# A change to a kernel

A Trainium2 kernel in Tile. Each change is traced through the code before it is run; then its result is given, and at the end why.

## The reference

~~~python
import numpy as np
import jax
import jax.numpy as jnp
def _softmax(x, axis=-1):
    return jax.nn.softmax(x, axis=axis)
def _gelu(x):
    return jax.nn.gelu(x, approximate=True)
def _silu(x):
    return jax.nn.silu(x)
def _sigmoid(x):
    return jax.nn.sigmoid(x)
def _layernorm(x, axis=-1, eps=1e-05):
    m = jnp.mean(x, axis=axis, keepdims=True)
    v = jnp.var(x, axis=axis, keepdims=True)
    return (x - m) / jnp.sqrt(v + eps)
def _scatter_add(tgt, idx, src, axis=0):
    return tgt.at[idx].add(src)
def _segment_sum(src, seg, n):
    return jax.ops.segment_sum(src, seg, n)
kernel_name = 'mk_prb_d1_jaxref_r4_b26716'
def setup_inputs(seed: int=0):
    np.random.seed(seed)
    _w = jnp.asarray
    def _L0_attn_setup():
        import jax, jax.numpy as jnp
        import numpy as np
        import math
        D_MODEL = 512
        NUM_HEADS = 16
        HEAD_DIM = D_MODEL // NUM_HEADS
        key = jax.random.key(seed)
        k_x, k_wqkv, k_bqkv, k_wo, k_bo = jax.random.split(key, 5)
        B, S = (2, 512)
        scale = 1.0 / math.sqrt(D_MODEL)
        return {'x': jax.random.normal(k_x, (B, S, D_MODEL), dtype=jnp.float32), 'w_qkv': jax.random.normal(k_wqkv, (3 * D_MODEL, D_MODEL), dtype=jnp.float32) * scale, 'b_qkv': jax.random.normal(k_bqkv, (3 * D_MODEL,), dtype=jnp.float32) * 0.01, 'w_out': jax.random.normal(k_wo, (D_MODEL, D_MODEL), dtype=jnp.float32) * scale, 'b_out': jax.random.normal(k_bo, (D_MODEL,), dtype=jnp.float32) * 0.01}
    _L0_attn_in = _L0_attn_setup()
    def _L0_ffn_setup():
        import jax, jax.numpy as jnp
        import numpy as np
        HIDDEN = 512
        INTER = 1408
        B, S = (2, 512)
        def _ternary(key, shape):
            return jax.random.randint(key, shape, -1, 2).astype(jnp.float32)
        key = jax.random.key(seed)
        ks = jax.random.split(key, 7)
        x = jax.random.normal(ks[0], (B, S, HIDDEN), dtype=jnp.float32)
        gate_w = _ternary(ks[1], (INTER, HIDDEN))
        up_w = _ternary(ks[2], (INTER, HIDDEN))
        down_w = _ternary(ks[3], (HIDDEN, INTER))
        gate_s = jax.random.uniform(ks[4], (INTER,), minval=0.01, maxval=0.1, dtype=jnp.float32)
        up_s = jax.random.uniform(ks[5], (INTER,), minval=0.01, maxval=0.1, dtype=jnp.float32)
        down_s = jax.random.uniform(ks[6], (HIDDEN,), minval=0.01, maxval=0.1, dtype=jnp.float32)
        return {'x': x, 'gate_w': gate_w, 'up_w': up_w, 'down_w': down_w, 'gate_s': gate_s, 'up_s': up_s, 'down_s': down_s}
    _L0_ffn_in = _L0_ffn_setup()
    _d = {'L0_attn_x': _L0_attn_in['x'], 'L0_attn_w_qkv': _L0_attn_in['w_qkv'], 'L0_attn_b_qkv': _L0_attn_in['b_qkv'], 'L0_attn_w_out': _L0_attn_in['w_out'], 'L0_attn_b_out': _L0_attn_in['b_out'], 'L0_ffn_gate_w': _L0_ffn_in['gate_w'], 'L0_ffn_up_w': _L0_ffn_in['up_w'], 'L0_ffn_down_w': _L0_ffn_in['down_w'], 'L0_ffn_gate_s': _L0_ffn_in['gate_s'], 'L0_ffn_up_s': _L0_ffn_in['up_s'], 'L0_ffn_down_s': _L0_ffn_in['down_s']}
    _x0 = _d['L0_attn_x']
    _d['L0_attn_x'] = jax.random.normal(jax.random.fold_in(jax.random.key(seed), 1), (16, 512, 512), dtype=_x0.dtype)
    del _x0
    return _d
def reference(L0_attn_x, L0_attn_w_qkv, L0_attn_b_qkv, L0_attn_w_out, L0_attn_b_out, L0_ffn_gate_w, L0_ffn_up_w, L0_ffn_down_w, L0_ffn_gate_s, L0_ffn_up_s, L0_ffn_down_s):
    def _L0_attn_ref(x, w_qkv, b_qkv, w_out, b_out):
        import jax, jax.numpy as jnp
        import numpy as np
        import math
        D_MODEL = 512
        NUM_HEADS = 16
        HEAD_DIM = D_MODEL // NUM_HEADS
        B, S, D = x.shape
        H, Hd = (NUM_HEADS, HEAD_DIM)
        qkv = jnp.einsum('bsd,ed->bse', x, w_qkv) + b_qkv
        qkv = qkv.reshape(B, S, 3, H, Hd)
        q = jnp.transpose(qkv[:, :, 0], (0, 2, 1, 3))
        k = jnp.transpose(qkv[:, :, 1], (0, 2, 1, 3))
        v = jnp.transpose(qkv[:, :, 2], (0, 2, 1, 3))
        scores = jnp.einsum('bhqd,bhkd->bhqk', q, k) / math.sqrt(Hd)
        causal = jnp.triu(jnp.full((S, S), -jnp.inf, dtype=scores.dtype), k=1)
        scores = scores + causal[None, None]
        attn = jax.nn.softmax(scores, axis=-1)
        out = jnp.einsum('bhqk,bhkd->bhqd', attn, v)
        out = jnp.transpose(out, (0, 2, 1, 3)).reshape(B, S, D)
        return jnp.einsum('bsd,ed->bse', out, w_out) + b_out
    def _L0_ffn_ref(x, gate_w, up_w, down_w, gate_s, up_s, down_s):
        import jax, jax.numpy as jnp
        import numpy as np
        HIDDEN = 512
        INTER = 1408
        B, S = (2, 512)
        def _ternary(key, shape):
            return jax.random.randint(key, shape, -1, 2).astype(jnp.float32)
        b, s, h = x.shape
        xf = x.reshape(b * s, h)
        g = jnp.einsum('th,ih->ti', xf, gate_w) * gate_s
        u = jnp.einsum('th,ih->ti', xf, up_w) * up_s
        hdn = jax.nn.silu(g) * u
        out = jnp.einsum('ti,hi->th', hdn, down_w) * down_s
        return out.reshape(b, s, -1)
    x = L0_attn_x
    xn = _layernorm(x, axis=-1)
    x = x + _L0_attn_ref(xn, L0_attn_w_qkv, L0_attn_b_qkv, L0_attn_w_out, L0_attn_b_out) + _L0_ffn_ref(xn, L0_ffn_gate_w, L0_ffn_up_w, L0_ffn_down_w, L0_ffn_gate_s, L0_ffn_up_s, L0_ffn_down_s)
    return x
_drawn_inputs = setup_inputs
def setup_inputs(seed=0):
    import zlib
    import numpy as np
    out = dict(_drawn_inputs(seed))
    spreads = {}
    factors = {'L0_attn_b_qkv': 8.0, 'L0_attn_b_out': 8.0}
    for name, (base, spread) in spreads.items():
        noise = np.random.default_rng([zlib.crc32(name.encode()), seed]).standard_normal(out[name].shape)
        drawn = base * np.exp(spread * noise) if base else spread * noise
        out[name] = jnp.asarray(drawn.astype(out[name].dtype))
    for name, factor in factors.items():
        out[name] = (out[name] * factor).astype(out[name].dtype)
    return out
~~~

## The kernel

This version passes the check below.

~~~python
import math
from contextlib import ExitStack
import concourse.bass as bass
import concourse.tile as tile
from concourse import mybir
from concourse.masks import make_identity
from concourse._compat import with_exitstack
F16 = mybir.dt.float16
F32 = mybir.dt.float32
I32 = mybir.dt.int32
AF = mybir.ActivationFunctionType
ALU = mybir.AluOpType
AX = mybir.AxisListType
PSUM = bass.MemoryType.PSUM
NB, S, D = 16, 512, 512
H, HD = 16, 32
I = 1408
P = 128
KC = D // P
IC = I // P
NT = S // P
NG = H // 4
EPS = 1e-5
KROW = 99
def newton_rsqrt(nc, y, v, t):
    yi = y.bitcast(I32)
    nc.vector.tensor_scalar(yi, v.bitcast(I32), 1, None, ALU.logical_shift_right)
    nc.vector.tensor_scalar(yi, yi, -1, 0x5F3759DF, ALU.mult, ALU.add)
    for _ in range(3):
        nc.vector.scalar_tensor_tensor(t, v, -0.5, y, ALU.mult, ALU.mult)
        nc.vector.tensor_tensor(t, t, y, ALU.mult)
        nc.vector.scalar_tensor_tensor(y, t, 1.5, y, ALU.add, ALU.mult)
@with_exitstack
def fast_path(ctx, tc, good, x, wqkvT, bqk, bv, woT, bo, wgT, wuT, wdT, gs, us, dsc, out):
    nc = tc.nc
    pool = lambda name, **kw: ctx.enter_context(tc.tile_pool(name=name, bufs=1, **kw))
    cp = pool("const")
    wk = pool("work")
    pp = pool("psum", space=PSUM)
    def tmp32(name, tag="tmp32", bufs=4):
        return wk.tile([P, 512], F32, tag=tag, name=name, bufs=bufs)
    def tmp16(name):
        return wk.tile([P, 512], F16, tag="tmp16", name=name, bufs=4)
    def mm(name, dt=F32):
        return pp.tile([P, 512], dt, tag="mm", name=name, bufs=3)
    ident = cp.tile([P, P], F32, name="ident")
    make_identity(nc, ident)
    ident16 = cp.tile([P, P], F16, name="ident16")
    nc.vector.tensor_copy(ident16, ident)
    sel = cp.tile([32, 4, P], F16, name="sel")
    sel16 = cp.tile([32, 16], F32, name="sel16")
    nc.vector.tensor_tensor(sel16, ident[0:32, 0:16], ident[0:32, 16:32], ALU.add)
    nc.vector.tensor_copy(
        sel.rearrange("p i (j d) -> p (i j) d", j=4), sel16.unsqueeze(2).to_broadcast([32, 16, 32])
    )
    mask = cp.tile([P, 512], mybir.dt.bfloat16, name="mask")
    nc.gpsimd.memset(mask, 0.0)
    nc.gpsimd.affine_select(
        mask[:, 384:512], mask[:, 384:512], [[-1, P]], ALU.is_ge, -1e30, base=0, channel_multiplier=1
    )
    bqk_c = cp.tile([P, 8], F32, name="bqk_c")
    bv_b = cp.tile([P, 512], F32, name="bv_b")
    bo_b = cp.tile([P, 512], F32, name="bo_b")
    ds_b = cp.tile([P, 512], F32, name="ds_b")
    gt_c = cp.tile([P, IC], F32, name="gt_c")
    gu_c = cp.tile([P, IC], F32, name="gu_c")
    flags = cp.tile([P, 48], F32, name="flags")
    vmin = cp.tile([P, NT], F32, name="vmin")
    nc.gpsimd.memset(vmin, 3e38)
    def absmax(col, src, axis=AX.X):
        nc.vector.tensor_reduce(flags[:, col : col + 1], src, axis, ALU.max, apply_absolute_value=True)
    def small_constants():
        nc.sync.dma_start(bqk_c, bqk)
        nc.sync.dma_start(bv_b, bv.partition_broadcast(P))
        gsus = tmp32("gsus", "r32", 1)
        gs_c, us_c = gsus[:, 0:IC], gsus[:, IC : 2 * IC]
        nc.sync.dma_start(gs_c, gs)
        nc.sync.dma_start(us_c, us)
        nc.sync.dma_start(bo_b, bo.partition_broadcast(P))
        nc.sync.dma_start(ds_b, dsc.partition_broadcast(P))
        nc.vector.tensor_scalar(bqk_c[:, 0:4], bqk_c[:, 0:4], 16.0 / math.sqrt(HD), None, ALU.mult)
        nc.vector.tensor_scalar(bqk_c[:, 4:8], bqk_c[:, 4:8], 8.0, None, ALU.mult)
        nc.vector.tensor_scalar(bv_b, bv_b, 32.0, None, ALU.mult)
        absmax(42, bqk_c[:, 0:4])
        absmax(43, bqk_c[:, 4:8])
        absmax(44, bv_b)
        absmax(45, gs_c)
        absmax(46, us_c)
        nc.vector.tensor_scalar(gt_c, gs_c, 2.0 ** -11, None, ALU.mult)
        nc.vector.scalar_tensor_tensor(gu_c, gs_c, 2.0 ** -17, us_c, ALU.mult, ALU.mult)
    NS = 2
    QSt = [cp.tile([P, 4, 512], F16, name=f"QS{n}") for n in range(NS)]
    KSt = [cp.tile([P, 4, 512], F16, name=f"KS{n}") for n in range(NS)]
    for n in range(NS):
        nc.gpsimd.memset(KSt[n][96:99], 2.0 ** -9)
        nc.gpsimd.memset(KSt[n][96:98], 4.0)
        nc.gpsimd.memset(KSt[n][96:97], 8192.0)
    wq_h = cp.tile([P, KC, 3 * D], F16, name="wq_h")
    wq_l = cp.tile([P, KC, 3 * D], F16, name="wq_l")
    wo_h = cp.tile([P, KC, D], F16, name="wo_h")
    wo_l = cp.tile([P, KC, D], F16, name="wo_l")
    wg = cp.tile([P, KC, I], F16, name="wg")
    wu = cp.tile([P, KC, I], F16, name="wu")
    wd = cp.tile([P, IC, D], F16, name="wd")
    stage_tags = (["tmp32"] * 4 + ["y"] * 4 + ["p32"] * 3 + ["xr"]) * 2
    stage_bufs = dict(tmp32=4, y=4, p32=3, xr=1)
    def load_split(src, h, l, name, tag):
        t = tmp32(name, tag, stage_bufs[tag])
        nc.sync.dma_start(t, src)
        nc.scalar.mul(h, t, 256.0)
        nc.vector.scalar_tensor_tensor(l, t, 256.0, h, ALU.mult, ALU.subtract)
    def load_wqkv(part):
        cols = slice(part * 512, part * 512 + 512)
        for kc in range(KC):
            load_split(
                wqkvT[kc * P : (kc + 1) * P, cols], wq_h[:, kc, cols], wq_l[:, kc, cols], f"wq_{part}_{kc}",
                stage_tags.pop(0),
            )
    def load_wo(kc):
        load_split(woT[kc * P : (kc + 1) * P, :], wo_h[:, kc, :], wo_l[:, kc, :], f"wo_{kc}", "y")
    def load_gu(c0):
        c1 = min(c0 + 512, I)
        for dst, src in ((wg, wgT), (wu, wuT)):
            nc.gpsimd.dma_start(dst[:, :, c0:c1], src[:, c0:c1].rearrange("(k p) f -> p k f", p=P))
    def load_wd(i0, i1):
        nc.gpsimd.dma_start(
            wd[:, i0:i1, :], wdT[i0 * P : i1 * P, :].rearrange("(k p) f -> p k f", p=P)
        )
    events = []
    def at(when, fn, *a):
        events.append((when, len(events), fn, a))
    def late(fn, *a):
        with tc.issue_after(last["rowmax"].ins):
            fn(*a)
    class Fill:
        def __init__(self):
            self.items, self.total = [], 0.0
        def pe(self, dur, fn, *a):
            self.items.append((dur, fn, a))
            self.total += dur
        def after(self, lag, fn, *a):
            self.items.append((None, fn, a, lag))
        def place(self, t0, length):
            t, k = t0, length / max(self.total, 1e-9)
            for it in self.items:
                if it[0] is None:
                    at(t + it[3], it[1], *it[2])
                else:
                    at(t, it[1], *it[2])
                    t += it[0] * k
    def mm_group(f, ps, ops, piece=4):
        n = len(ops)
        def run(k0, k1):
            for k in range(k0, k1):
                l, r = ops[k]()
                nc.tensor.matmul(ps(), l, r, start=(k == 0), stop=(k == n - 1))
        for k0 in range(0, n, piece):
            k1 = min(k0 + piece, n)
            f.pe(0.2135 * (k1 - k0), run, k0, k1)
    class Lazy:
        def __init__(self, make):
            self.make, self.t = make, None
        def __call__(self):
            if self.t is None:
                self.t = self.make()
            return self.t
    st = [dict() for _ in range(NB)]
    grp = {}
    last = {}
    def ln_load(b):
        s = st[b]
        s["xs"] = []
        for tb in range(NT):
            xc = wk.tile([P, 512], F32, tag="xc", name=f"xc_{b}_{tb}", bufs=4)
            nc.sync.dma_start(xc, x[b, tb * P : (tb + 1) * P, :])
            s["xs"].append(xc)
        s["mv"] = wk.tile([P, NT, 2], F32, tag="mv", name=f"mv_{b}", bufs=2)
        s["bs"] = wk.tile([P, NT, 6], F32, tag="bs", name=f"bs_{b}", bufs=1)
    def ln_stat(b, tb):
        s = st[b]
        nc.vector.bn_stats(s["bs"][:, tb, :], s["xs"][tb])
        nc.vector.bn_aggr(s["mv"][:, tb, :], s["bs"][:, tb, :])
    def ln_rstd(b):
        s = st[b]
        v, y, t = (wk.tile([P, NT], F32, tag="ln_" + n, name=f"ln_{n}_{b}", bufs=1) for n in "vyt")
        nc.vector.tensor_scalar(v, s["mv"][:, :, 1], EPS, 2.0 ** -20, ALU.add, ALU.mult)
        nc.vector.tensor_tensor(vmin, vmin, s["mv"][:, :, 1], ALU.min)
        newton_rsqrt(nc, y, v, t)
        s["rstd"] = y
    def ln_norm(b, tb):
        s = st[b]
        xc = s["xs"][tb]
        nc.vector.tensor_scalar(
            xc, xc, s["mv"][:, tb, 0:1], s["rstd"][:, tb : tb + 1], ALU.subtract, ALU.mult
        )
    def ln_tr(f, b, kc):
        s = st[b]
        ps = Lazy(lambda: mm(f"lnT_{b}_{kc}"))
        def tr():
            if kc == 0:
                s["xh"] = wk.tile([P, KC, 512], F16, tag="xh", name=f"xh_{b}", bufs=2)
                s["xl"] = wk.tile([P, KC, 512], F16, tag="xl", name=f"xl_{b}", bufs=2)
            for tb in range(NT):
                nc.tensor.transpose(
                    ps()[:, tb * P : (tb + 1) * P], s["xs"][tb][:, kc * P : (kc + 1) * P], ident
                )
        f.pe(0.45, tr)
        f.after(0.3, lambda: nc.scalar.copy(s["xh"][:, kc, :], ps()))
        f.after(1.0, lambda: nc.vector.tensor_tensor(s["xl"][:, kc, :], ps(), s["xh"][:, kc, :], ALU.subtract))
    def qk_proj(f, b, g, which):
        s = st[b]
        off = which * 512 + g * P
        nm = f"{b}_{g}_{which}"
        ps = Lazy(lambda: mm("qk_" + nm))
        t = Lazy(lambda: tmp32("qkt_" + nm))
        h = Lazy(lambda: tmp16("qkh_" + nm))
        l = Lazy(lambda: tmp16("qkl_" + nm))
        mm_group(
            f,
            ps,
            [
                (lambda w=w, xx=xx, kc=kc: (w[:, kc, off : off + P], s[xx][:, kc, :]))
                for w, xx in ((wq_h, "xh"), (wq_h, "xl"), (wq_l, "xh"))
                for kc in range(KC)
            ],
        )
        sc = 2.0 ** -14 / math.sqrt(HD) if which == 0 else 2.0 ** -15
        bias = bqk_c[:, 4 * which + g : 4 * which + g + 1]
        f.after(0.3, lambda: nc.scalar.activation(t(), ps(), AF.Identity, bias=bias, scale=sc))
        f.after(1.2, lambda: nc.vector.tensor_copy(h(), t()))
        f.after(1.8, lambda: nc.gpsimd.tensor_tensor(l(), t(), h(), ALU.subtract))
        s[("qk", g, which)] = (h, l)
    def qk_place(b, g):
        slot = (b * NG + g) % NS
        for which in (0, 1):
            h, l = st[b].pop(("qk", g, which))
            dst = (QSt if which == 0 else KSt)[slot]
            order = (h, h, l) if which == 0 else (h, l, h)
            for r, src in enumerate(order):
                nc.sync.dma_start(dst[32 * r : 32 * r + 32], src())
    def v_proj(f, b, tb):
        s = st[b]
        ps = Lazy(lambda: mm(f"v_{b}_{tb}"))
        t = Lazy(lambda: tmp32(f"vt_{b}_{tb}"))
        if tb == 0:
            s["vh"] = Lazy(lambda: wk.tile([P, NT, 512], F16, tag="vh", name=f"vh_{b}", bufs=2))
            s["vl"] = Lazy(lambda: wk.tile([P, NT, 512], F16, tag="vl", name=f"vl_{b}", bufs=2))
        mm_group(
            f,
            ps,
            [
                (lambda w=w, xx=xx, kc=kc: (s[xx][:, kc, tb * P : (tb + 1) * P], w[:, kc, 1024:1536]))
                for xx, w in (("xh", wq_h), ("xh", wq_l), ("xl", wq_h))
                for kc in range(KC)
            ],
        )
        def cast():
            nc.vector.scalar_tensor_tensor(t(), ps(), 2.0 ** -13, bv_b, ALU.mult, ALU.add)
            nc.vector.tensor_copy(s["vh"]()[:, tb, :], t())
        f.after(0.3, cast)
        f.after(
            1.5, lambda: nc.gpsimd.tensor_tensor(s["vl"]()[:, tb, :], t(), s["vh"]()[:, tb, :], ALU.subtract)
        )
    def s1_step(when, b, g, j, i):
        slot = (b * NG + g) % NS
        c = j * 4 + i
        n = (i + 1) * P
        ps = Lazy(lambda: pp.tile([P, 512], F32, tag="s1", name=f"s1_{b}_{g}_{j}_{i}", bufs=2))
        d = grp[(b, g)]
        def score():
            nc.tensor.matmul(
                ps()[:, :n],
                QSt[slot][0:96, j, i * P : (i + 1) * P],
                KSt[slot][0:96, j, 0:n],
                start=True,
                stop=True,
            )
        def rowmax():
            last["rowmax"] = nc.vector.tensor_tensor_reduce(
                ps()[:, :n], ps()[:, :n], mask[:, 512 - n :], -(2.0 ** -7), 3e38, ALU.add, ALU.min,
                d["negm"]()[:, c : c + 1],
            )
        def rowsum():
            nc.scalar.activation(
                ps()[:, :n], ps()[:, :n], AF.Exp, bias=d["negm"]()[:, c : c + 1], scale=-1.0,
                accum_out=d["den"]()[:, c : c + 1],
            )
        at(when, score)
        at(when + 0.35, rowmax)
        at(when + 0.55 + 0.15 + 0.001 * n, rowsum)
    def s1_fin(when, b, g):
        slot = (b * NG + g) % NS
        d = grp[(b, g)]
        nm = f"{b}_{g}"
        pc = Lazy(lambda: wk.tile([P, 80], F16, tag="pc", name="pc_" + nm, bufs=1))
        ps = Lazy(lambda: pp.tile([P, 512], F16, tag="s2", name="mT_" + nm, bufs=2))
        mT = Lazy(lambda: wk.tile([80, P], F16, tag="mT", name="mTs_" + nm, bufs=2))
        def pieces():
            p, negm, den = pc(), d["negm"](), d["den"]()
            r1 = wk.tile([P, 16], F32, tag="r1", name="r1_" + nm, bufs=1)
            r2 = wk.tile([P, 16], F32, tag="r2", name="r2_" + nm, bufs=1)
            rd = wk.tile([P, 16], F32, tag="rd", name="rd_" + nm, bufs=1)
            nc.vector.tensor_scalar(p[:, 32:48], negm, 2.0 ** -6, None, ALU.mult)
            nc.vector.scalar_tensor_tensor(r1, p[:, 32:48], -64.0, negm, ALU.mult, ALU.add)
            nc.vector.tensor_scalar(p[:, 48:64], r1, 32.0, None, ALU.mult)
            nc.vector.scalar_tensor_tensor(r2, p[:, 48:64], -(2.0 ** -5), r1, ALU.mult, ALU.add)
            nc.vector.tensor_scalar(p[:, 64:80], r2, 2.0 ** 16, None, ALU.mult)
            nc.vector.reciprocal(
                rd.rearrange("p (i j) -> p j i", i=4), den.rearrange("p (j i) -> p j i", i=4)
            )
            nc.vector.tensor_scalar(p[:, 0:16], rd, 512.0, None, ALU.mult)
            nc.vector.scalar_tensor_tensor(p[:, 16:32], rd, 512.0, p[:, 0:16], ALU.mult, ALU.subtract)
        def place():
            nc.vector.tensor_copy(mT(), ps()[:80, :P])
            nc.sync.dma_start(QSt[slot][96:99].rearrange("p j (i c) -> p (j i) c", i=4), mT()[32:80])
            d["rT"] = mT()[0:32]
        at(when, pieces)
        at(when + 1.2, lambda: nc.tensor.transpose(ps()[:80, :P], pc(), ident16))
        at(when + 1.5, place)
    def s2_step(when, b, g, kb, js):
        d = grp[(b, g)]
        slot = (b * NG + g) % NS
        nm = f"{b}_{g}_{kb}_{js[0]}"
        n = S - kb * P
        w = n * len(js)
        ps = Lazy(lambda: pp.tile([P, 512], F32, tag="s2", name="s2_" + nm, bufs=2))
        p32 = Lazy(lambda: tmp32("p_" + nm, "p32", 3))
        ph = Lazy(lambda: wk.tile([P, 512], F16, tag="ph", name="ph_" + nm, bufs=7))
        pl = Lazy(lambda: wk.tile([P, 512], F16, tag="pl", name="pl_" + nm, bufs=7))
        def score():
            for u, j in enumerate(js):
                nc.tensor.matmul(
                    ps()[:, u * n : (u + 1) * n],
                    KSt[slot][0:KROW, j, kb * P : (kb + 1) * P],
                    QSt[slot][0:KROW, j, kb * P : 512],
                    start=True,
                    stop=True,
                )
        def causal():
            dg = p32()[:, :w].rearrange("p (u n) -> p u n", n=n)[:, :, 0:P]
            nc.gpsimd.affine_select(
                dg, dg, [[0, len(js)], [1, P]], ALU.is_ge, 0.0, base=0, channel_multiplier=-1
            )
        at(when, score)
        at(when + 0.35, lambda: nc.scalar.activation(p32()[:, :w], ps()[:, :w], AF.Exp, scale=2.0 ** -7))
        at(when + 0.95, causal)
        at(when + 1.5, lambda: nc.scalar.mul(ph()[:, :w], p32()[:, :w], 2.0 ** 15))
        at(
            when + 2.1,
            lambda: nc.vector.scalar_tensor_tensor(
                pl()[:, :w], p32()[:, :w], 2.0 ** 15, ph()[:, :w], ALU.mult, ALU.subtract
            ),
        )
        for u, j in enumerate(js):
            d[("p", kb, j)] = tuple(
                (lambda z=z, u=u: z()[:, u * n : (u + 1) * n]) for z in (ph, pl)
            )
    def av_step(when, b, g, kb):
        d = grp[(b, g)]
        def run(ps_i, vn, pi):
            for j in range(4):
                f = g * P + j * 32
                nc.tensor.matmul(
                    d["av"]()[j * 32 : (j + 1) * 32, kb * P : 512],
                    st[b][vn]()[:, kb, f : f + 32],
                    d[("p", kb, j)][pi](),
                    start=(kb == 0 and ps_i == 0),
                    stop=(kb == 3 and ps_i == 2),
                    skip_group_check=True,
                )
        for ps_i, (vn, pi) in enumerate((("vh", 0), ("vl", 0), ("vh", 1))):
            at(when + 0.3 * ps_i, run, ps_i, vn, pi)
    def av_fin(when, b, g):
        d = grp[(b, g)]
        nm = f"{b}_{g}"
        R = Lazy(lambda: pp.tile([P, 512], F32, tag="s2", name="R_" + nm, bufs=2))
        r = Lazy(lambda: tmp32("Rs_" + nm, "r32", 1))
        oh = Lazy(lambda: wk.tile([P, 512], F16, tag="oh", name="oh_" + nm, bufs=5))
        ol = Lazy(lambda: wk.tile([P, 512], F16, tag="ol", name="ol_" + nm, bufs=5))
        def spread():
            for i in range(4):
                nc.tensor.matmul(R()[:, i * P : (i + 1) * P], sel[:, i, :], d["rT"], start=True, stop=True)
        at(when - 1.3, spread)
        at(when - 0.9, lambda: nc.scalar.copy(r(), R()))
        at(
            when + 0.3,
            lambda: nc.vector.scalar_tensor_tensor(r(), d["av"](), 2.0 ** -24, r(), ALU.mult, ALU.mult),
        )
        at(when + 1.2, lambda: nc.scalar.copy(oh(), r()))
        at(when + 1.9, lambda: nc.gpsimd.tensor_tensor(ol(), r(), oh(), ALU.subtract))
        st[b][("o", g)] = (oh, ol)
    def ffn_chunk(f, b, ic):
        s = st[b]
        nm = f"{b}_{ic}"
        pg = Lazy(lambda: mm("g_" + nm))
        pu = Lazy(lambda: mm("u_" + nm))
        t = Lazy(lambda: tmp32("ft_" + nm))
        hh = Lazy(lambda: wk.tile([P, 512], F16, tag="hh", name="hh_" + nm, bufs=11))
        hl = Lazy(lambda: wk.tile([P, 512], F16, tag="hl", name="hl_" + nm, bufs=11))
        s[("hd", ic)] = (hh, hl)
        ops = lambda w: [
            (lambda xx=xx, kc=kc: (w[:, kc, ic * P : (ic + 1) * P], s[xx][:, kc, :]))
            for kc in range(KC)
            for xx in ("xh", "xl")
        ]
        mm_group(f, pg, ops(wg))
        f.after(0.3, lambda: nc.scalar.activation(t(), pg(), AF.Tanh, scale=gt_c[:, ic : ic + 1]))
        f.after(1.1, lambda: nc.vector.scalar_tensor_tensor(t(), t(), 1.0, pg(), ALU.add, ALU.mult))
        mm_group(f, pu, ops(wu))
        f.after(
            0.3,
            lambda: nc.vector.scalar_tensor_tensor(t(), pu(), gu_c[:, ic : ic + 1], t(), ALU.mult, ALU.mult),
        )
        f.after(1.2, lambda: nc.scalar.copy(hh(), t()))
        f.after(2.0, lambda: nc.gpsimd.tensor_tensor(hl(), t(), hh(), ALU.subtract))
    def down_tile(f, b, tb):
        s = st[b]
        ps = Lazy(lambda: mm(f"dn_{b}_{tb}"))
        xr = Lazy(lambda: wk.tile([P, 512], F32, tag="xr", name=f"xr_{b}_{tb}", bufs=1))
        y = Lazy(lambda: wk.tile([P, 512], F32, tag="y", name=f"y_{b}_{tb}", bufs=4))
        s[("y", tb)] = y
        f.after(0.0, lambda: nc.sync.dma_start(xr(), x[b, tb * P : (tb + 1) * P, :]))
        f.after(2.5, lambda: nc.gpsimd.tensor_tensor(xr(), xr(), bo_b, ALU.add))
        mm_group(
            f,
            ps,
            [
                (lambda ic=ic, u=u: (s[("hd", ic)][u]()[:, tb * P : (tb + 1) * P], wd[:, ic, :]))
                for ic in range(IC)
                for u in range(2)
            ],
        )
        f.after(
            0.3, lambda: nc.vector.scalar_tensor_tensor(y(), ps(), 2.0 ** -4, ds_b, ALU.mult, ALU.mult)
        )
        f.after(1.1, lambda: nc.gpsimd.tensor_tensor(y(), y(), xr(), ALU.add))
    def out_tile(f, b, tb):
        s = st[b]
        ps = Lazy(lambda: mm(f"op_{b}_{tb}"))
        mm_group(
            f,
            ps,
            [
                (lambda g=g, u=u, w=w: (s[("o", g)][u]()[:, tb * P : (tb + 1) * P], w[:, g, :]))
                for g in range(NG)
                for u, w in ((0, wo_h), (0, wo_l), (1, wo_h))
            ],
        )
        f.after(
            0.3,
            lambda: nc.vector.scalar_tensor_tensor(
                s[("y", tb)](), ps(), 2.0 ** -13, s[("y", tb)](), ALU.mult, ALU.add
            ),
        )
        f.after(1.2, lambda: nc.sync.dma_start(out[b, tb * P : (tb + 1) * P, :], s[("y", tb)]()))
    exact_src = [
        (w, src, kc, c0, min(512, I - c0))
        for w, src in ((wg, wgT), (wu, wuT))
        for kc in range(KC)
        for c0 in (0, 512, 1024)
    ] + [(wd, wdT, ic, 0, 512) for ic in range(IC)]
    def weight_exact(k):
        w, src, a, c0, n = exact_src[k]
        t = wk.tile([P, 512], F32, tag="xr", name=f"exact_{k}", bufs=1)
        nc.sync.dma_start(t[:, :n], src[a * P : (a + 1) * P, c0 : c0 + n])
        nc.vector.scalar_tensor_tensor(
            t[:, :n], t[:, :n], 1.0, w[:, a, c0 : c0 + n], ALU.mult, ALU.not_equal,
            accum_out=flags[:, k : k + 1],
        )
    ranges = cp.tile([P, 44], F32, name="ranges")
    rng_src = [(wq_h, kc, 512 * k) for k in range(3) for kc in range(KC)]
    rng_src += [(wo_h, kc, 0) for kc in range(KC)]
    rng_cols = {38: (0, 4), 39: (4, 8), 40: (8, 12), 41: (12, 16)}
    for col, w in ((35, wg), (36, wu), (37, wd)):
        k0 = len(rng_src)
        if w is wd:
            rng_src += [(w, ic, 0) for ic in range(IC)]
        else:
            rng_src += [(w, kc, c0) for kc in range(KC) for c0 in (0, 704)]
        rng_cols[col] = (k0, len(rng_src))
    def weight_range(k):
        w, a, c0 = rng_src[k]
        n = 704 if (w is wg or w is wu) else 512
        nc.vector.tensor_reduce(
            ranges[:, k : k + 1], w[:, a, c0 : c0 + n], AX.X, ALU.max, apply_absolute_value=True
        )
    def count_good():
        for col, (k0, k1) in rng_cols.items():
            nc.vector.tensor_reduce(flags[:, col : col + 1], ranges[:, k0:k1], AX.X, ALU.max)
        nc.vector.tensor_reduce(flags[:, 47:48], vmin, AX.X, ALU.min, negate=True)
        ps = mm("flagT")
        nc.tensor.transpose(ps[:48, :P], flags, ident)
        m = cp.tile([48, 1], F32, name="flag_max")
        nc.vector.tensor_reduce(m, ps[:48, :P], AX.X, ALU.max)
        ps1 = mm("flagR")
        nc.tensor.transpose(ps1[:1, :48], m, ident[:48, :48])
        lim = tmp32("limits")[:1, :144].rearrange("o (k n) -> o k n", k=3)
        lo, hi, ok = lim[:, 0, :], lim[:, 1, :], lim[:, 2, :]
        nc.gpsimd.memset(lo, -3e38)
        nc.gpsimd.memset(lo[:, 38:42], 4.0)
        nc.gpsimd.memset(lo[:, 45:47], 2.0 ** -6)
        nc.gpsimd.memset(hi, 0.0)
        nc.gpsimd.memset(hi[:, 35:38], 1.0)
        nc.gpsimd.memset(hi[:, 38:42], 256.0)
        nc.gpsimd.memset(hi[:, 42:43], 64 * 16.0 / math.sqrt(HD))
        nc.gpsimd.memset(hi[:, 43:44], 64 * 8.0)
        nc.gpsimd.memset(hi[:, 44:45], 64 * 32.0)
        nc.gpsimd.memset(hi[:, 45:47], 0.12)
        nc.gpsimd.memset(hi[:, 47:48], -(2.0 ** -40))
        nc.vector.tensor_tensor(lo, ps1[:1, :48], lo, ALU.is_ge)
        nc.vector.tensor_tensor(hi, ps1[:1, :48], hi, ALU.is_le)
        nc.vector.tensor_tensor(ok, lo, hi, ALU.mult)
        nc.vector.tensor_reduce(lo[:, 0:1], ok, AX.X, ALU.add)
        nc.vector.tensor_copy(good, lo[:, 0:1])
    NSLOT = NB * NG
    def attention_slot(s, t0, T):
        if s + 1 < NSLOT:
            b, g = divmod(s + 1, NG)
            nm = f"{b}_{g}"
            grp[(b, g)] = dict(
                negm=Lazy(lambda: wk.tile([P, 16], F32, tag="negm", name="negm_" + nm, bufs=2)),
                den=Lazy(lambda: wk.tile([P, 16], F32, tag="den", name="den_" + nm, bufs=2)),
                av=Lazy(lambda: pp.tile([P, 512], F32, tag="av", name="av_" + nm, bufs=1)),
            )
            for k in range(16):
                s1_step(t0 + T * 0.84 * k / 16, b, g, k // 4, k % 4)
            s1_fin(t0 + T * 0.84 + 1.2, b, g)
        if s >= 0:
            b, g = divmod(s, NG)
            t = t0 + 2.0
            dt = T * 0.80 / 11
            for kb in range(4):
                per = (1, 1, 2, 4)[kb]
                for j in range(0, 4, per):
                    s2_step(t, b, g, kb, tuple(range(j, j + per)))
                    t += dt
                av_step(t - dt + 3.4, b, g, kb)
            av_fin(t - dt + 4.7, b, g)
            if s + 2 < NSLOT:
                at(t - dt + 0.6, qk_place, *divmod(s + 2, NG))
    def fillers(s):
        f = Fill()
        b, g = divmod(s, NG)
        if s + 2 < NSLOT:
            for which in (0, 1):
                qk_proj(f, *divmod(s + 2, NG), which)
        if g == 1 and b > 0:
            for tb in range(NT):
                out_tile(f, b - 1, tb)
                if b + 1 < NB:
                    ln_tr(f, b + 1, tb)
        if g == 1 and b == 0:
            for kc in range(KC):
                ln_tr(f, b + 1, kc)
        for ic in (range(2 if b == 0 else 0, 6), range(6, 8), range(8, IC), ())[g]:
            ffn_chunk(f, b, ic)
        if g == 2 and b + 1 < NB:
            for tb in range(NT):
                v_proj(f, b + 1, tb)
        if g == 3:
            for tb in range(NT):
                down_tile(f, b, tb)
        return f
    ln_load(0)
    load_wqkv(0)
    load_wqkv(1)
    small_constants()
    for tb in range(NT):
        ln_stat(0, tb)
    ln_rstd(0)
    for tb in range(NT):
        ln_norm(0, tb)
    load_wqkv(2)
    for c0 in (0, 512, 1024):
        load_gu(c0)
    for i0 in (0, 4, 8):
        load_wd(i0, min(i0 + 4, IC))
    f = Fill()
    for kc in range(KC):
        ln_tr(f, 0, kc)
    f.pe(1.5, lambda: None)
    for which in (0, 1):
        qk_proj(f, 0, 0, which)
    f.after(3.5, qk_place, 0, 0)
    f.place(0.0, f.total)
    start = f.total
    f = Fill()
    for which in (0, 1):
        qk_proj(f, 0, 1, which)
    f.after(3.5, qk_place, 0, 1)
    for tb in range(NT):
        v_proj(f, 0, tb)
    for ic in range(2):
        ffn_chunk(f, 0, ic)
    f.place(start, f.total + 2.3)
    attention_slot(-1, start + 3.7, f.total + 1.6)
    start += f.total + 5.3
    for kc in range(KC):
        at(start + 10 + 10 * kc, load_wo, kc)
    for s in range(NSLOT):
        b, g = divmod(s, NG)
        f = fillers(s)
        T = f.total + 7.4
        attention_slot(s, start, T)
        f.place(start, T)
        if g == 0 and b + 1 < NB:
            at(start, ln_load, b + 1)
            for tb in range(NT):
                at(start + 8 + 4 * tb, late, ln_stat, b + 1, tb)
            at(start + 24, late, ln_rstd, b + 1)
            for tb in range(NT):
                at(start + 26 + 2 * tb, late, ln_norm, b + 1, tb)
        if s >= 8 and s - 8 < len(rng_src):
            at(start + 0.5 * T, late, weight_range, s - 8)
        k = s - 8 - s // 4 + 2
        if s >= 8 and g < 3 and k < len(exact_src):
            at(start + 0.25 * T, late, weight_exact, k)
        if s == NSLOT - 2:
            at(start, count_good)
        start += T
    f = Fill()
    for tb in range(NT):
        out_tile(f, NB - 1, tb)
    f.place(start + 3.0, 12.0)
    events.sort(key=lambda e: e[:2])
    with tc.manual_schedule(engines={mybir.EngineType.PE}):
        for _, _, fn, a in events:
            fn(*a)
@with_exitstack
def general_path(ctx, tc, x, wqkvT, bqk, bv, woT, bo, wgT, wuT, wdT, gs, us, dsc, out):
    nc = tc.nc
    pool = lambda name, n, **kw: ctx.enter_context(tc.tile_pool(name=name, bufs=n, **kw))
    cp, wk, tp = pool("g_const", 1), pool("g_work", 1), pool("g_tmp", 2)
    pp = pool("g_psum", 2, space=PSUM)
    mm = lambda name: pp.tile([P, 512], F32, tag="mm", name=name)
    ident = cp.tile([P, P], F32, name="g_ident")
    make_identity(nc, ident)
    mask = cp.tile([P, 512], F32, name="g_mask")
    nc.gpsimd.memset(mask, 0.0)
    nc.gpsimd.affine_select(
        mask[:, 384:512], mask[:, 384:512], [[-1, P]], ALU.is_ge, -3e38, base=0, channel_multiplier=1
    )
    wq_s = cp.tile([P, KC, 3 * D], F32, name="g_wq")
    wo_s = cp.tile([P, KC, D], F32, name="g_wo")
    wg_s = cp.tile([P, KC, I], F32, name="g_wg")
    wu_s = cp.tile([P, KC, I], F32, name="g_wu")
    wd_s = cp.tile([P, IC, D], F32, name="g_wd")
    for dst, src in ((wq_s, wqkvT), (wo_s, woT), (wg_s, wgT), (wu_s, wuT), (wd_s, wdT)):
        nc.sync.dma_start(dst, src.rearrange("(k p) f -> p k f", p=P))
    b_c = cp.tile([P, 8], F32, name="g_bqk")
    gs_c = cp.tile([P, IC], F32, name="g_gs")
    us_c = cp.tile([P, IC], F32, name="g_us")
    for dst, src in ((b_c, bqk), (gs_c, gs), (us_c, us)):
        nc.sync.dma_start(dst, src)
    bv_b = cp.tile([P, 512], F32, name="g_bv")
    bo_b = cp.tile([P, 512], F32, name="g_bo")
    ds_b = cp.tile([P, 512], F32, name="g_ds")
    for dst, src in ((bv_b, bv), (bo_b, bo), (ds_b, dsc)):
        nc.sync.dma_start(dst, src.partition_broadcast(P))
    with tc.For_i(0, NB, 1) as b:
        xT = wk.tile([P, KC, 512], F32, name="g_xT")
        qk = wk.tile([P, 8, 512], F32, name="g_qk")
        v = wk.tile([P, NT, 512], F32, name="g_v")
        o = wk.tile([P, KC, 512], F32, name="g_o")
        hd = wk.tile([P, IC, 512], F32, name="g_hd")
        for tb in range(NT):
            xc = tp.tile([P, 512], F32, name=f"g_x{tb}", tag="t")
            nc.sync.dma_start(xc, x[bass.ds(b, 1), tb * P : (tb + 1) * P, :].rearrange("o p f -> (o p) f"))
            bs = tp.tile([P, 6], F32, name=f"g_bs{tb}", tag="bs")
            mv = tp.tile([P, 2], F32, name=f"g_mv{tb}", tag="mv")
            r = tp.tile([P, 3], F32, name=f"g_r{tb}", tag="r")
            nc.vector.bn_stats(bs, xc)
            nc.vector.bn_aggr(mv, bs)
            nc.vector.tensor_scalar(r[:, 0:1], mv[:, 1:2], EPS, None, ALU.add)
            newton_rsqrt(nc, r[:, 1:2], r[:, 0:1], r[:, 2:3])
            nc.vector.tensor_scalar(xc, xc, mv[:, 0:1], r[:, 1:2], ALU.subtract, ALU.mult)
            ps = mm(f"g_tr{tb}")
            for kc in range(KC):
                nc.tensor.transpose(ps[:, kc * P : (kc + 1) * P], xc[:, kc * P : (kc + 1) * P], ident)
            nc.scalar.copy(
                xT[:, :, tb * P : (tb + 1) * P], ps.rearrange("p (k n) -> p k n", k=KC)
            )
        for c in range(8):
            ps = mm(f"g_qk{c}")
            for kc in range(KC):
                nc.tensor.matmul(
                    ps, wq_s[:, kc, c * P : (c + 1) * P], xT[:, kc, :], start=(kc == 0), stop=(kc == KC - 1)
                )
            nc.scalar.activation(qk[:, c, :], ps, AF.Identity, bias=b_c[:, c : c + 1])
        for tb in range(NT):
            ps = mm(f"g_v{tb}")
            for kc in range(KC):
                nc.tensor.matmul(
                    ps,
                    xT[:, kc, tb * P : (tb + 1) * P],
                    wq_s[:, kc, 2 * D : 3 * D],
                    start=(kc == 0),
                    stop=(kc == KC - 1),
                )
            nc.vector.tensor_tensor(v[:, tb, :], ps, bv_b, ALU.add)
        for c in range(KC):
            av = pp.tile([P, 512], F32, tag="av", name=f"g_av{c}")
            for j in range(4):
                rows = slice(32 * j, 32 * j + 32)
                for i in range(NT):
                    n = (i + 1) * P
                    tag = f"{c}_{j}_{i}"
                    ps = mm(f"g_s{tag}")
                    nc.tensor.matmul(
                        ps[:, :n],
                        qk[rows, c, i * P : (i + 1) * P],
                        qk[rows, 4 + c, 0:n],
                        start=True,
                        stop=True,
                        tile_position=(32 * j, 0),
                    )
                    sc = tp.tile([P, 512], F32, tag="t", name=f"g_sc{tag}")
                    m = tp.tile([P, 2], F32, tag="m", name=f"g_m{tag}")
                    nc.vector.scalar_tensor_tensor(
                        sc[:, :n], ps[:, :n], 1.0 / math.sqrt(HD), mask[:, 512 - n :], ALU.mult, ALU.add
                    )
                    nc.vector.tensor_reduce(m[:, 0:1], sc[:, :n], AX.X, ALU.max, negate=True)
                    nc.scalar.activation(
                        sc[:, :n], sc[:, :n], AF.Exp, bias=m[:, 0:1], accum_out=m[:, 1:2]
                    )
                    nc.vector.reciprocal(m[:, 1:2], m[:, 1:2])
                    nc.vector.tensor_scalar(sc[:, :n], sc[:, :n], m[:, 1:2], None, ALU.mult)
                    pt = mm(f"g_pt{tag}")
                    for kb in range(i + 1):
                        nc.tensor.transpose(
                            pt[:, kb * P : (kb + 1) * P], sc[:, kb * P : (kb + 1) * P], ident
                        )
                    pT = tp.tile([P, 512], F32, tag="pT", name=f"g_pT{tag}")
                    nc.scalar.copy(pT[:, :n], pt[:, :n])
                    for kb in range(i + 1):
                        nc.tensor.matmul(
                            av[rows, i * P : (i + 1) * P],
                            v[:, kb, c * P + 32 * j : c * P + 32 * j + 32],
                            pT[:, kb * P : (kb + 1) * P],
                            start=(kb == 0),
                            stop=(kb == i),
                            skip_group_check=True,
                        )
            nc.vector.tensor_copy(o[:, c, :], av)
        for ic in range(IC):
            pss = []
            for nm, w in (("g", wg_s), ("u", wu_s)):
                ps = mm(f"g_f{nm}{ic}")
                for kc in range(KC):
                    nc.tensor.matmul(
                        ps, w[:, kc, ic * P : (ic + 1) * P], xT[:, kc, :], start=(kc == 0), stop=(kc == KC - 1)
                    )
                pss.append(ps)
            t = tp.tile([P, 512], F32, tag="t", name=f"g_t{ic}")
            e = tp.tile([P, 512], F32, tag="pT", name=f"g_e{ic}")
            nc.vector.tensor_scalar(t, pss[0], gs_c[:, ic : ic + 1], 0.5, ALU.mult, ALU.mult)
            nc.scalar.activation(e, t, AF.Tanh)
            nc.vector.scalar_tensor_tensor(t, e, 1.0, t, ALU.add, ALU.mult)
            nc.vector.scalar_tensor_tensor(hd[:, ic, :], pss[1], us_c[:, ic : ic + 1], t, ALU.mult, ALU.mult)
        for tb in range(NT):
            tok = slice(tb * P, (tb + 1) * P)
            ps = mm(f"g_dn{tb}")
            for ic in range(IC):
                nc.tensor.matmul(ps, hd[:, ic, tok], wd_s[:, ic, :], start=(ic == 0), stop=(ic == IC - 1))
            po = mm(f"g_op{tb}")
            for kc in range(KC):
                nc.tensor.matmul(po, o[:, kc, tok], wo_s[:, kc, :], start=(kc == 0), stop=(kc == KC - 1))
            y = tp.tile([P, 512], F32, tag="t", name=f"g_y{tb}")
            xr = tp.tile([P, 512], F32, tag="pT", name=f"g_xr{tb}")
            nc.sync.dma_start(xr, x[bass.ds(b, 1), tok, :].rearrange("o p f -> (o p) f"))
            nc.vector.tensor_tensor(xr, xr, bo_b, ALU.add)
            nc.vector.tensor_tensor(xr, po, xr, ALU.add)
            nc.vector.tensor_tensor(y, ps, ds_b, ALU.mult)
            nc.vector.tensor_tensor(y, y, xr, ALU.add)
            nc.sync.dma_start(out[bass.ds(b, 1), tok, :].rearrange("o p f -> (o p) f"), y)
def _program(tc, a, out):
    nc = tc.nc
    pick = lambda q, bq: (a["x"], a[q], a[bq]) + tuple(
        a[k] for k in ("bv", "woT", "bo", "wgT", "wuT", "wdT", "gs", "us", "dsc")
    )
    with tc.tile_pool(name="flag", bufs=1) as fp:
        good = fp.tile([1, 1], I32, name="good")
        fast_path(tc, good, *pick("wqkvP", "bqkP"), out)
        n = nc.values_load(good, min_val=0, max_val=48)
        with tc.If(n < 48):
            general_path(tc, *pick("wqkvT", "bqk"), out)
def kernel(**inputs):
    import numpy as np
    import concourse.bacc as bacc
    from concourse.bass_utils import run_bass_kernel_spmd
    a = {k.split("_", 1)[1]: np.asarray(v) for k, v in inputs.items()}
    def perm(w):
        qk = w[:1024].reshape(8, 4, 32, -1).swapaxes(1, 2).reshape(1024, -1)
        return np.concatenate([qk, w[1024:].reshape(512, -1)], 0)
    bq = a["attn_b_qkv"]
    feeds = [
        ("x", a["attn_x"]),
        ("wqkvP", perm(a["attn_w_qkv"]).T),
        ("wqkvT", a["attn_w_qkv"].T),
        ("bqkP", perm(bq)[:1024].reshape(8, 128).T),
        ("bqk", bq[:1024].reshape(8, 128).T),
        ("bv", bq[1024:]),
        ("woT", a["attn_w_out"].T),
        ("bo", a["attn_b_out"]),
        ("wgT", a["ffn_gate_w"].T),
        ("wuT", a["ffn_up_w"].T),
        ("wdT", a["ffn_down_w"].T),
        ("gs", a["ffn_gate_s"].reshape(IC, P).T),
        ("us", a["ffn_up_s"].reshape(IC, P).T),
        ("dsc", a["ffn_down_s"]),
    ]
    nc = bacc.Bacc("TRN2", target_bir_lowering=False, num_devices=1)
    arrays, aps = {}, []
    for (name, v) in feeds:
        v = np.ascontiguousarray(v)
        arrays["in_" + name] = v
        aps.append(nc.dram_tensor("in_" + name, v.shape, mybir.dt.from_np(v.dtype), kind="ExternalInput").ap())
    o = nc.dram_tensor("out_0", (NB, S, D), F32, kind="ExternalOutput").ap()
    with tile.TileContext(nc, schedule_with_timeline_sim=True) as tc:
        _program(tc, dict(zip((n for n, _ in feeds), aps)), o)
    r = run_bass_kernel_spmd(nc, [arrays], core_ids=[0])
    return r.results[0]["out_0"]
~~~

## The check

Each version is built for the chip and then run in the instruction-level simulator with its race detector on. The run must end, and the outputs must be finite and agree with the reference within bounds. A version can fail by a data race, a semaphore race, a deadlock, NaN or inf, wrong values, a read of memory that it has not written, or a refusal by the build. The simulator fills memory that was never written with NaN and refuses most reads of bytes that still belong to an earlier tile. Tile gives a tile its slot at its first write; tiles of one tag take their slots in the order in which the code first writes them, while other ready work may be reordered; a deadlock over slots is found when the kernel is built.

## Change 1, to the kernel above

~~~diff
--- before.py
+++ after.py
@@ -148,14 +148,15 @@
                 else:
                     at(t, it[1], *it[2])
                     t += it[0] * k
-    def mm_group(f, ps, ops, piece=4):
+    def mm_group(f, ps, ops, piece=4, first=0, last=None):
         n = len(ops)
         def run(k0, k1):
             for k in range(k0, k1):
                 l, r = ops[k]()
                 nc.tensor.matmul(ps(), l, r, start=(k == 0), stop=(k == n - 1))
-        for k0 in range(0, n, piece):
-            k1 = min(k0 + piece, n)
+        last = n if last is None else last
+        for k0 in range(first, last, piece):
+            k1 = min(k0 + piece, last)
             f.pe(0.2135 * (k1 - k0), run, k0, k1)
     class Lazy:
         def __init__(self, make):
@@ -434,25 +435,29 @@
             0.3, lambda: nc.vector.scalar_tensor_tensor(y(), ps(), 2.0 ** -4, ds_b, ALU.mult, ALU.mult)
         )
         f.after(1.1, lambda: nc.gpsimd.tensor_tensor(y(), y(), xr(), ALU.add))
-    def out_tile(f, b, tb):
-        s = st[b]
-        ps = Lazy(lambda: mm(f"op_{b}_{tb}"))
-        mm_group(
-            f,
-            ps,
-            [
-                (lambda g=g, u=u, w=w: (s[("o", g)][u]()[:, tb * P : (tb + 1) * P], w[:, g, :]))
-                for g in range(NG)
-                for u, w in ((0, wo_h), (0, wo_l), (1, wo_h))
-            ],
-        )
-        f.after(
-            0.3,
-            lambda: nc.vector.scalar_tensor_tensor(
-                s[("y", tb)](), ps(), 2.0 ** -13, s[("y", tb)](), ALU.mult, ALU.add
-            ),
-        )
-        f.after(1.2, lambda: nc.sync.dma_start(out[b, tb * P : (tb + 1) * P, :], s[("y", tb)]()))
+    def out_tile(f, b, tb, tag="mm", upto=NG):
+        s = st[b]
+        bufs = 3 if tag == "mm" else 2
+        ps = Lazy(lambda: pp.tile([P, 512], F32, tag=tag, name=f"op_{b}_{tb}", bufs=bufs))
+        ops = [
+            (lambda g=g, u=u, w=w: (s[("o", g)][u]()[:, tb * P : (tb + 1) * P], w[:, g, :]))
+            for g in range(NG)
+            for u, w in ((0, wo_h), (0, wo_l), (1, wo_h))
+        ]
+        def finish(f):
+            if upto < NG:
+                mm_group(f, ps, ops, first=3 * upto)
+            f.after(
+                0.3,
+                lambda: nc.vector.scalar_tensor_tensor(
+                    s[("y", tb)](), ps(), 2.0 ** -13, s[("y", tb)](), ALU.mult, ALU.add
+                ),
+            )
+            f.after(1.2, lambda: nc.sync.dma_start(out[b, tb * P : (tb + 1) * P, :], s[("y", tb)]()))
+        mm_group(f, ps, ops, last=3 * upto)
+        if upto < NG:
+            return finish
+        finish(f)
     exact_src = [
         (w, src, kc, c0, min(512, I - c0))
         for w, src in ((wg, wgT), (wu, wuT))
@@ -552,7 +557,8 @@
         if g == 1 and b == 0:
             for kc in range(KC):
                 ln_tr(f, b + 1, kc)
-        for ic in (range(2 if b == 0 else 0, 6), range(6, 8), range(8, IC), ())[g]:
+        cuts = (3, 6, 8, IC, IC) if b == 0 else (0, 6, 8, IC, IC) if b + 1 < NB else (0, 5, 6, IC, IC)
+        for ic in range(cuts[g], cuts[g + 1]):
             ffn_chunk(f, b, ic)
         if g == 2 and b + 1 < NB:
             for tb in range(NT):
@@ -560,7 +566,11 @@
         if g == 3:
             for tb in range(NT):
                 down_tile(f, b, tb)
+            if b == NB - 1:
+                for tb in range(NT):
+                    ends.append(out_tile(f, b, tb, "s1" if tb < 2 else "mm", NG - 1))
         return f
+    ends = []
     ln_load(0)
     load_wqkv(0)
     load_wqkv(1)
@@ -590,10 +600,10 @@
     f.after(3.5, qk_place, 0, 1)
     for tb in range(NT):
         v_proj(f, 0, tb)
-    for ic in range(2):
+    for ic in range(3):
         ffn_chunk(f, 0, ic)
     f.place(start, f.total + 2.3)
-    attention_slot(-1, start + 3.7, f.total + 1.6)
+    attention_slot(-1, start + 8.0, f.total - 2.0)
     start += f.total + 5.3
     for kc in range(KC):
         at(start + 10 + 10 * kc, load_wo, kc)
@@ -619,11 +629,11 @@
             at(start, count_good)
         start += T
     f = Fill()
-    for tb in range(NT):
-        out_tile(f, NB - 1, tb)
-    f.place(start + 3.0, 12.0)
+    for fn in ends:
+        fn(f)
+    f.place(start + 3.0, f.total)
     events.sort(key=lambda e: e[:2])
-    with tc.manual_schedule(engines={mybir.EngineType.PE}):
+    with tc.manual_schedule(engines={mybir.EngineType.PE, mybir.EngineType.SP}):
         for _, _, fn, a in events:
             fn(*a)
 @with_exitstack
~~~

### Trace

1. The hunks, in order.
 - `mm_group` gains `first` and `last`, so a K-group can be emitted in two parts.
 - `out_tile` gains `tag` and `upto`; its PSUM tile may use tag `s1` (bufs 2) or `mm` (bufs 3), and it may return `finish`.
 - `cuts` replaces the FFN chunk ranges per slot.
 - In slot 63 four partial `out_tile` calls are added, collected in `ends`.
 - The prologue places three FFN chunks instead of two, and `attention_slot(-1, ...)` moves to `start + 8.0` with `f.total - 2.0`.
 - The tail runs `fn(f)` for `ends` over `f.total`.
 - `manual_schedule` now fixes SP as well as PE.

2. `mm_group`. There are n = 12 operands. With `last=9` the pieces are 0–4, 4–8, 8–9; with `first=9` the piece is 9–12. `start=(k == 0)` and `stop=(k == n - 1)` still use n = 12, so one start and one stop occur. The parameter `last` hides the dict `last` only inside `mm_group`, where `last["rowmax"]` is not read. Sound.

3. Could the open accumulation be cleared by another group? The Trainium skill says a starting matmul clears the bits of the whole 2 KiB bank over the quadrants it writes. Each `[P, 512]` F32 tile fills one bank: mm 3 + s1 2 + s2 2 + av 1 = 8 banks. In slot 63 `if s + 1 < NSLOT` is false, so no s1 step competes; `op_15_0` and `op_15_1` take the two s1 banks. `op_15_2` and `op_15_3` take two mm banks after the `dn` tiles, and no later mm tile is asked for. The bank of each open group stays its own.

4. Are the operands of the partial groups emitted first? They read `("o", 0..2)`. For s = 62 the filler is 5 chunks × 3.416 = 17.08, so T = 24.48. `ol` of group 2 is emitted at about 2 + 0.727·24.48 + 4.7 + 1.9 = 26.4, some 1.9 into slot 63. The out tiles come after all the down matmuls (18.8 units, stretched), so they follow. The g = 3 part waits for the tail at `start + 3.0`; slot 63 has T = 33.9, so its `ol` comes at about 33.3, before the tail. Closed.

5. `cuts`. For b = 0: prologue 0–2, then 3–5, 6–7, 8–10. For the middle batches: 0–5, 6–7, 8–10. For b = 15: 0–4, 5, 6–10. Every chunk is produced once before `down_tile` in g = 3, and hh/hl have 11 buffers. Complete.

6. Prologue timing. f.total = 5.124 + 10.248 + 10.248 = 25.62. `qk_place(0, 0)` is at start + 3.5 and the first score at start + 8.0. T = 23.62; the last rowsum falls near 27.8, `pieces` at 8 + 19.84 + 1.2 = 29.04, `place` at 30.54. Slot 0 starts at 30.92 and its s2 begins at +2.0. The rows 96:99 are thus written before their read.

7. Does a shorter slot 0 disturb events at fixed offsets? These are set in slot g = 0: `at(start + 8 + 4 * tb, late, ln_stat, ...)`, `at(start + 24, late, ln_rstd, ...)`, `at(start + 26 + 2 * tb, late, ln_norm, ...)`. Norms of batch 1 are therefore emitted at start0 + 26, 28, 30, 32. The transposes of batch 1 are `ln_tr(f, b + 1, kc)` in slot 1, placed after its two `qk_proj`.

8. Before the change, slot 0 held 5.124 + 4·3.416 = 18.788, T = 26.188. Slot 1 totals 5.124 + 1.8 + 6.832 = 13.756, T = 21.156, stretch 1.538. The first `ln_tr` came at 26.188 + 5.124·1.538 = 34.07, after 32.

9. After the change slot 0 holds 5.124 + 3·3.416 = 15.372, T = 22.772. Slot 1 is unchanged. `ln_tr` for kc = 0 now comes at 22.772 + 7.880 = 30.65; kc = 1 at 31.34; kc = 2 at 32.04; kc = 3 at 32.73. The norm of tb = 3 is still at 32.00. So `events.sort` emits the kc = 0 and kc = 1 transposes of `s["xs"][3]` before its in-place `ln_norm`.

10. Does anything restore the order? Tile tracks dependencies in emission order: the transposes read what the DMA wrote, and the later norm is ordered behind them as a write after read. `late` adds only an edge from the last rowmax. So no race and no unwritten memory arises; the transposes deterministically see raw x.

11. How far off is raw x? `ln_rstd` forms `v` as (var + EPS)·2^-20, so `y` is 1024/std and a normalised value is about 1024 times raw x. For batch 1, tokens 384–511, features 0–255, `xh`/`xl` hold values some 1000 times too small. Half of the features effectively vanish from q, k, v, gate and up for those tokens: large errors in out[1, 384:512], but finite. The fast-path flags test only weights, biases, scales and `vmin`, which this does not touch, so `general_path` does not replace the result.

12. Other batches: a middle g = 0 slot has T = 5.124 + 20.496 + 7.4 = 33.0, beyond 32, so they are in order. b = 15 has no later norm.

13. Can SP in fixed order stop everything first? The xr DMA of tile tb+1 (`f.after(0.0, ...)`) precedes the last read of xr tile tb (`f.after(1.1, ...)`) with bufs=1, so SP waits there. That read is a Pool add needing earlier matmuls, the earlier y slot, and xr's own earlier DMA, none behind the blocked DMA on SP. The out DMAs that free y are in the earlier g = 1 slot, ahead on SP. `ln_load(b + 1)` needs xc tiles whose transposes lie in an earlier slot. No cycle appears in the printed lines.

14. Weighing. The split accumulation, bank use and chunk counts hold, and the SP order shows no cycle, though that leaves some doubt. The slot-0 shortening puts two transposes ahead of a normalisation on every schedule. The forecast is finite wrong values in batch 1.

Verdict before the run: it gives wrong values (chance of passing: 4 in 100).

### Result

The version gave wrong values.

~~~text
output 0 (16, 512, 512): relative error 9.771e-02 (under 2e-2 is asked for); farthest at (1, 465, 321): -0.5176120400428772 for -8.663789749145508
~~~

## Trying a fix

Step 9 found this fault: batch 1, token 465 of (1, 465, 321), lies in tb = 3, whose `ln_norm` is emitted at 32.00 after two transposes. The 9.771e-02 matches a local loss. The norms must precede 30.65; respacing them keeps the new chunk split.

~~~diff
--- before.py
+++ after.py
@@ -620,5 +620,5 @@
             at(start + 24, late, ln_rstd, b + 1)
             for tb in range(NT):
-                at(start + 26 + 2 * tb, late, ln_norm, b + 1, tb)
+                at(start + 25 + 1.5 * tb, late, ln_norm, b + 1, tb)
         if s >= 8 and s - 8 < len(rng_src):
             at(start + 0.5 * T, late, weight_range, s - 8)
~~~

The norms now come at 25, 26.5, 28 and 29.5: after `ln_rstd` at 24, and before the first transpose at 30.65. Other batches start their transposes later still. No tile, buffer or SP event is added. Each norm may hang behind an earlier rowmax, whose score is already emitted, so no cycle follows. What remains is a second fault hidden by the wrong values, most likely in the split output accumulation; the counts there hold. Chance of passing: 93 in 100.

The patched version passed the check.

The run confirms that the respaced norms cure the fault; the patched version was not run on a chip. The patch only moves emission times and gives up no part of the change. The last norm, at 29.5, now leads the first transpose, at 30.65, by 1.15. The offsets stay fixed, so a still shorter slot 0 could reverse them again; tying `ln_stat`, `ln_rstd` and `ln_norm` to T would mend that.

## Why change 1 failed

The rule that decides the case comes from the code: `events.sort` fixes the emission order by time, and dependencies are then traced in that order, so an in-place write emitted after a read is held behind it. Before the change, slot 0 was long enough to leave a margin of 2.07 between the last norm and the first transpose. A chip would compute the same wrong values, since the emitted program itself has the wrong order.

The trace in hindsight. The forecast was right, and steps 8 to 11 decided it; their times hold when recounted, as do 25.62, 23.62, 30.54 and 30.92 in step 6, 26.4 in step 4 and 33.0 in step 12. Step 4's "at about 33.3" is 2 + 24.64 + 4.7 + 1.9 = 33.24; the tail still starts later, at 36.87. The doubt in step 13 over SP order ends with the runs: the failing version reached an output comparison, and the patched version passed with SP still in fixed order. No second fault showed.

To carry over. When work is moved between slots of a time-sorted emission schedule, recompute every event with a fixed offset against consumers whose time scales with slot length, the first batch separately, since an in-place write emitted after a reader that needs its result gives wrong values without any race.
